# A change to a kernel

A Trainium2 kernel in Tile for eight cores. Each change is traced through the code before it is run; then its result is given, and at the end why.

## The inputs

From the reference program:

~~~python
kernel_name = 'mk_perceiver_d1_seqx_r2_06c047'
~~~

The reference program's inputs, by name, type and shape, before any split over the cores:

~~~text
x: bfloat16 [2, 128, 512]
ctx_1024: bfloat16 [2, 2048, 512]
L0_xattn_Wq: bfloat16 [512, 512]
L0_xattn_bq: bfloat16 [512]
L0_xattn_Wk: bfloat16 [512, 512]
L0_xattn_bk: bfloat16 [512]
L0_xattn_Wv: bfloat16 [512, 512]
L0_xattn_bv: bfloat16 [512]
L0_xattn_Wo: bfloat16 [512, 512]
L0_xattn_bo: bfloat16 [512]
L0_attn_wq: bfloat16 [512, 512]
L0_attn_bq: bfloat16 [512]
L0_attn_wk: bfloat16 [512, 512]
L0_attn_bk: bfloat16 [512]
L0_attn_wv: bfloat16 [512, 512]
L0_attn_bv: bfloat16 [512]
L0_attn_wo: bfloat16 [512, 512]
L0_attn_bo: bfloat16 [512]
L0_attn_gamma: bfloat16 [512]
L0_attn_beta: bfloat16 [512]
L0_ffn_W_router: bfloat16 [512, 4]
L0_ffn_W1: bfloat16 [4, 512, 2048]
L0_ffn_b1: bfloat16 [4, 2048]
L0_ffn_Wo: bfloat16 [2048, 512]
L0_ffn_bo: bfloat16 [512]
L0_ffn_ln_gamma: bfloat16 [512]
L0_ffn_ln_beta: bfloat16 [512]
~~~

## The kernel

This version passes the check below. Parts that the changes do not touch are left out, as marked.

~~~python
from contextlib import nullcontext
import numpy as np
import concourse.bass as bass
from concourse import mybir
BF = mybir.dt.bfloat16
F32 = mybir.dt.float32
I32 = mybir.dt.int32
U16 = mybir.dt.uint16
AF = mybir.ActivationFunctionType
OP = mybir.AluOpType
AX = mybir.AxisListType
SCALE = float(1.0 / np.sqrt(32.0))
L_LO, L_HI = 1e-20, 1e30
def input_shard_spec():
    m = ("core_a", "core_b", "hbm")
    return {
        "ctx_1024": ("core_a", ("core_b", "hbm"), None),
        "L0_ffn_W1": (None, None, m),
        "L0_ffn_b1": (None, m),
        "L0_ffn_Wo": (m, None),
    }
COLS = ["L0_xattn_bq", "L0_xattn_bk"]
ROWS = ["L0_xattn_bv", "L0_xattn_bo", "L0_attn_bq", "L0_attn_bk", "L0_attn_bv", "L0_attn_bo", "L0_attn_beta", "L0_ffn_bo",
        "L0_attn_gamma", "L0_ffn_ln_gamma", "L0_ffn_ln_beta"]
class Kern:
    def __init__(self, tc, ins, out, wp, psp, psl):
        self.tc, self.nc, self.ins, self.out = tc, tc.nc, ins, out
        self.wp, self.psp, self.psl = wp, psp, psl
        self.pre = ""
    def S(self, shape, dt=BF, name=None):
        return self.wp.tile(list(shape), dt, name=self.pre + name)
    def PB(self, shape, dt=F32):
        return self.psp.tile(list(shape), dt, name="p", tag="p")
    def PS(self, shape):
        return self.pss.tile(list(shape), F32, name="s", tag="s")
    def PQ(self, shape):
        return self.psq.tile(list(shape), F32, name="q", tag="q")
    def PL(self, shape):
        return self.psl.tile(list(shape), F32, name="l", tag="l")
    def loads(self):
        nc, ins, S = self.nc, self.ins, self.S
# ... lines 42 to 46 left out
        nc.gpsimd.affine_select(out=self.ident[:], in_=self.ident[:], compare_op=OP.is_equal, fill=0.0, base=0, pattern=[[-1, 128]], channel_multiplier=1)
        def view(key):
            return ins[key].rearrange("(k p) n -> p k n", p=128)
        def w512(name, key):
            t = S([128, 4, 512], name=name)
            nc.sync.dma_start(out=t[:], in_=view(key))
            return t
# ... lines 54 to 58 left out
        for i, key in enumerate(COLS):
# ... lines 60 to 63 left out
        self.wk, self.wq = S([128, 4, 512], name="wk"), S([128, 4, 512], name="wq")
        def half(t, key, h):
            nc.sync.dma_start(out=t[:, :, 256 * h:256 * h + 256], in_=view(key)[:, :, 256 * h:256 * h + 256])
        half(self.wk, "L0_xattn_Wk", 0)
        half(self.wq, "L0_xattn_Wq", 0)
        self.wv = w512("wv", "L0_xattn_Wv")
        half(self.wk, "L0_xattn_Wk", 1)
        half(self.wq, "L0_xattn_Wq", 1)
        rt = S([1, len(ROWS), 512], name="rowt")
        self.row = {}
        for i, key in enumerate(ROWS):
            nc.gpsimd.dma_start(out=rt[:, i, :], in_=ins[key].unsqueeze(0))
            self.row[key] = rt[:, i, :]
        self.rt = rt
        self.b1r = S([8, 128], name="b1r")
        nc.gpsimd.dma_start(out=self.b1r[:], in_=ins["L0_ffn_b1"].rearrange("e (m p) -> (e m) p", p=128))
        self.wrb = S([128, 4, 4], name="wrb")
        nc.gpsimd.dma_start(out=self.wrb[:], in_=ins["L0_ffn_W_router"].rearrange("(k p) e -> p k e", p=128))
        self.xwo = w512("xwo", "L0_xattn_Wo")
        self.xo = S([32, 512], name="xo")
        for b in range(2):
            nc.sync.dma_start(out=self.xo[16 * b:16 * b + 16, :], in_=ins["x"][b][bass.ds(pid * 16, 16), :])
        self.aw = [w512("a" + k, "L0_attn_" + k) for k in ("wq", "wk", "wv", "wo")]
        self.w1 = S([128, 16, 256], name="w1")
        w1v = ins["L0_ffn_W1"].rearrange("e h i -> (e h) i").rearrange("(ek p) i -> p ek i", p=128)
        nc.sync.dma_start(out=self.w1[:, 0:8], in_=w1v[:, 0:8])
        nc.sync.dma_start(out=self.w1[:, 8:16], in_=w1v[:, 8:16])
        self.fwo = S([128, 2, 512], name="fwo")
        nc.sync.dma_start(out=self.fwo[:], in_=ins["L0_ffn_Wo"].rearrange("(m p) n -> p m n", p=128))
        self.ones = S([128, 256], name="ones")
        nc.vector.memset(self.ones[:], 1.0)
        self.sel = S([128, 4, 8, 4], name="sel")
        nc.vector.memset(self.sel[:], 0.0)
        for hq in range(4):
            nc.vector.memset(self.sel[:, hq, :, hq:hq + 1], 1.0)
        self.lg = S([32, 8], F32, name="lg")
        nc.vector.memset(self.lg[:], -3.0e38)
# ... lines 101 to 103 left out
    def consts(self):
        nc, S = self.nc, self.S
# ... lines 106 to 112 left out
        bonesf = S([128, 4, 32], F32, name="bonesf")
        nc.vector.tensor_scalar(bonesf[:], fb, 1.0 / 512.0, None, OP.mult)
        self.bonesf = bonesf[:].rearrange("p r j -> p (r j)")
# ... lines 116 to 120 left out
        self.c512 = S([128, 128], name="c512")
        nc.gpsimd.memset(self.c512[:], 1.0 / 512.0)
        self.bsel = S([128, 4, 4, 32], name="bsel")
        nc.gpsimd.tensor_copy(self.bsel[:], iv[:, 0:4, :].unsqueeze(3).to_broadcast([128, 4, 4, 32]))
        self.sums = {k: S([128, n], F32, name="sum_" + k) for k, n in (("xwo", 4), ("awo", 4), ("fwo", 2))}
    def row_sums(self, key, w, ks):
        for k in ks:
            self.nc.vector.tensor_reduce(self.sums[key][:, k:k + 1], w[:, k, :], axis=AX.X, op=OP.add)
    def center(self, key, w, n):
        nc, S = self.nc, self.S
        nm = S([128, n], F32, name="nm_" + key)
        nc.vector.tensor_scalar(nm[:], self.sums[key][:], -1.0 / 512.0, None, OP.mult)
        wc = S([128, n, 512], name="c_" + key)
        for k in range(n):
            nc.vector.tensor_scalar(wc[:, k, :], w[:, k, :], nm[:, k:k + 1], None, OP.add)
        return wc
    def pk_rows(self, i0, n):
        t = self.PQ([128, n, 128])
        for q in range(4):
            self.nc.tensor.matmul(t[32 * q:32 * q + 32], lhsT=self.ones[0:1, 0:32], rhs=self.rt[:, i0:i0 + n, 128 * q:128 * q + 128],
                                  start=True, stop=True, tile_position=(0, 32 * q))
        return t
    def late_rows(self):
        nc, S = self.nc, self.S
        self.wr = S([128, 4, 4], F32, name="wr")
        nc.gpsimd.tensor_copy(self.wr[:], self.wrb[:])
        i0 = ROWS.index("L0_attn_bo")
        t = self.pk_rows(i0, 3)
        u = self.pk_rows(i0 + 3, 3)
        c3 = S([128, 3, 128], F32, name="pk_c")
        self.sb3 = S([128, 3], F32, name="pk_s")
        for i in range(3):
            nc.scalar.activation(c3[:, i], t[:, i], AF.Copy, accum_out=self.sb3[:, i:i + 1])
        d3 = S([128, 3, 128], F32, name="pk_d")
        nc.scalar.copy(d3[:], u[:])
        self.pk = {k: (c3 if i < 3 else d3)[:, i % 3] for i, k in enumerate(ROWS[i0:])}
    def late_consts(self):
        nc, S = self.nc, self.S
        pm = self.PB([128, 3])
        nc.tensor.matmul(pm[:], lhsT=self.bonesf, rhs=self.sb3[:], start=True, stop=True)
        self.mrow = S([128, 3], F32, name="pk_m")
        nc.vector.tensor_copy(self.mrow[:], pm[:])
        for i, key in enumerate(ROWS[-6:-3]):
            nc.gpsimd.tensor_scalar(self.pk[key], self.pk[key], self.mrow[:, i:i + 1], None, OP.subtract)
        pb = self.PB([128, 8], BF)
        nc.tensor.transpose(pb[:], self.b1r[:], self.ident[0:8, 0:8])
        self.b1c = S([128, 4, 2], F32, name="b1c")
        nc.vector.tensor_copy(self.b1c[:].rearrange("p e m -> p (e m)"), pb[:])
    def bv_cols(self):
        nc, S = self.nc, self.S
        pbv = self.PB([128, 4])
        for k in range(4):
            nc.tensor.matmul(pbv[:, k:k + 1], lhsT=self.row["L0_xattn_bv"][:, 128 * k:128 * k + 128], rhs=self.ones[0:1, 0:1], start=True, stop=True)
        self.bvT = S([128, 4, 32], name="bvT")
        nc.vector.tensor_copy(self.bvT[:], pbv[:].unsqueeze(2).to_broadcast([128, 4, 32]))
    def prep(self):
        nc, S = self.nc, self.S
        self.consts()
        self.cT = S([128, 4, 512], name="cT")
        self.xT = S([128, 4, 128], name="xT")
        self.bcol = S([128, 2, 4], F32, name="bcol")
        self.KT = S([128, 4, 512], name="KT")
        self.QT = S([128, 4, 128], name="QT")
        self.V = S([128, 4, 512], name="V")
    def trans_c(self, kc):
        nc = self.nc
        pt = self.PB([128, 4, 128], BF)
        for k in range(4):
            nc.tensor.transpose(pt[:, k, :], self.cn[:, kc, 128 * k:128 * k + 128], self.ident[:])
        (nc.vector.tensor_copy if kc % 2 else nc.scalar.copy)(self.cT[:, :, 128 * kc:128 * kc + 128], pt[:])
    def warm(self, n):
        t = self.PB([128, 512])
        for _ in range(n):
            self.nc.tensor.matmul(t[:], lhsT=self.dummy[:, 0:128], rhs=self.dummy[:], start=True, stop=True)
    def bias_cols(self):
        nc = self.nc
        pbc = self.PB([128, 8], BF)
        nc.tensor.transpose(pbc[:], self.brow[:], self.ident[0:8, 0:8])
        nc.vector.tensor_copy(self.bcol[:].rearrange("p a b -> p (a b)"), pbc[:])
    def ln_x_stats(self):
        nc, S = self.nc, self.S
        st = S([128, 6], F32, name="st")
        nc.vector.bn_stats(st[:], self.xn[:])
        self.mv = S([128, 2], F32, name="mv")
        nc.vector.bn_aggr(self.mv[:], st[:])
        self.rx = self.rsqrt(self.mv[:, 1:2], self.epsc[:, 0:1], "lx")
    def ln_x(self):
        self.xh = self.S([128, 512], name="xh")
        self.nc.vector.tensor_scalar(self.xh[:], self.xn[:], self.mv[:, 0:1], self.rx[:], OP.subtract, OP.mult)
    def trans_x(self):
        nc = self.nc
        pt = self.PB([128, 4, 128], BF)
        for k in range(4):
            nc.tensor.transpose(pt[:, k, :], self.xh[:, 128 * k:128 * k + 128], self.ident[:])
        nc.vector.tensor_copy(self.xT[:], pt[:])
    def proj_k(self, c, act=False):
        nc, mm = self.nc, self.nc.tensor.matmul
        pk = self.PB([128, 512])
        for k in range(4):
            mm(pk[:], lhsT=self.wk[:, k, 128 * c:128 * c + 128], rhs=self.cT[:, k, :], start=(k == 0), stop=(k == 3))
        if act:
            nc.scalar.activation(self.KT[:, c, :], pk[:], AF.Identity, bias=self.bcol[:, 1, c:c + 1])
        else:
            nc.vector.tensor_scalar(self.KT[:, c, :], pk[:], self.bcol[:, 1, c:c + 1], None, OP.add)
    def proj_q(self, c):
        nc, mm = self.nc, self.nc.tensor.matmul
        pq = self.PB([128, 128])
        for k in range(4):
            mm(pq[:], lhsT=self.wq[:, k, 128 * c:128 * c + 128], rhs=self.xT[:, k, :], start=(k == 0), stop=(k == 3))
        nc.vector.tensor_scalar(self.QT[:, c, :], pq[:], self.bcol[:, 0, c:c + 1], None, OP.add)
    def proj_v(self, kc):
        nc, mm = self.nc, self.nc.tensor.matmul
        pv = self.PB([128, 512])
        for k in range(4):
            mm(pv[:], lhsT=self.cT[:, k, 128 * kc:128 * kc + 128], rhs=self.wv[:, k, :], start=(k == 0), stop=(k == 3))
        nc.vector.tensor_copy(self.V[:, kc, :], pv[:])
    def scores(self, n):
        hq, rp = n // 2, n % 2
        t = self.PS([128, 2, 4, 128])
        for kc in range(4):
            for ri in range(2):
                r = 2 * rp + ri
                self.nc.tensor.matmul(t[:, ri, kc, :], lhsT=self.KT[32 * r:32 * r + 32, hq, 128 * kc:128 * kc + 128],
                                      rhs=self.QT[32 * r:32 * r + 32, hq, :], start=True, stop=True, tile_position=(32 * r, 0))
        return t
    def probs(self, n, mb):
        nc = self.nc
        hq, rp = n // 2, n % 2
        t = self.scores(n)
        pT = self.wp.tile([128, 2, 4, 128], BF, name=self.pre + "pT", bufs=2 if mb is not None else 8)
        if mb is None:
            nc.scalar.activation(pT[:], t[:], AF.Exp, scale=SCALE)
        else:
            sm = self.wp.tile([128, 2, 4, 128], F32, name="sm", bufs=1)
            for ri in range(2):
                for kc in range(4):
                    nc.vector.tensor_sub(sm[:, ri, kc, :], t[:, ri, kc, :], mb[:, 2 * rp + ri, hq, :])
            nc.scalar.activation(pT[:], sm[:], AF.Exp, scale=SCALE)
        return pT
    def av(self, hq, pts, pl, snd1):
        mm = self.nc.tensor.matmul
        po = self.PB([128, 128])
        for kc in range(4):
            for r in range(4):
                h = 4 * hq + r
                mm(po[32 * r:32 * r + 32, :], lhsT=self.V[:, kc, 32 * h:32 * h + 32], rhs=pts[r // 2][:, r % 2, kc, :],
                   start=(kc == 0), stop=(kc == 3), tile_position=(0, 32 * r))
        for kc in range(4):
            for r in range(4):
                mm(pl[32 * r:32 * r + 32, :], lhsT=self.sel[:, hq].rearrange("p a b -> p (a b)"), rhs=pts[r // 2][:, r % 2, kc, :],
                   start=(hq == 0 and kc == 0), stop=(hq == 3 and kc == 3), tile_position=(0, 32 * r))
        self.nc.vector.tensor_copy(snd1[:, :, 16 * hq:16 * hq + 16], po[:].rearrange("p (s t) -> p s t", s=8))
    def true_max(self, cc, sem, mxs, mxr):
        nc, S, PB, mm = self.nc, self.S, self.PB, self.nc.tensor.matmul
        mx = S([128, 4, 4], F32, name="mx")
        for rp in range(2):
            for hq in range(4):
                t = self.PS([128, 2, 512])
                for ri in range(2):
                    r = 2 * rp + ri
                    mm(t[:, ri, :], lhsT=self.QT[32 * r:32 * r + 32, hq, :], rhs=self.KT[32 * r:32 * r + 32, hq, :], start=True, stop=True, tile_position=(32 * r, 0))
                nc.vector.tensor_reduce(mx[:, 2 * rp:2 * rp + 2, hq], t[:], axis=AX.X, op=OP.max)
        nc.vector.tensor_copy(mxs[:], mx[:].rearrange("p a b -> p (a b)"))
        inc = cc.remote_dma_broadcast_einops(mxr[:], mxs[:], remote_sem=sem, repeat="R p f -> S p R f")
        cc.wait_inc(sem, inc, acquire=[mxr[:]])
        tab = np.where(np.arange(2)[:, None] == np.arange(8)[None, :] // 4, 0.0, -3.0e38).astype(np.float32)
        pen = S([128, 8], F32, name="pen")
        nc.sync.dma_start(out=pen[:], in_=nc.inline_tensor(tab, name="pen_tab")[bass.ds(nc.sync.partition_id() // 4, 1), :].to_broadcast([128, 8]))
        mw = S([128, 8, 16], F32, name="mw")
        nc.vector.tensor_tensor(mw[:], mxr[:], pen[:].unsqueeze(2).to_broadcast([128, 8, 16]), OP.add)
        mg = S([128, 16], name="mg")
        nc.vector.tensor_reduce(mg[:], mw[:].rearrange("p r f -> p f r"), axis=AX.X, op=OP.max)
        pm = PB([16, 128], BF)
        nc.tensor.transpose(pm[:], mg[:], self.ident[:])
        mgT = S([16, 128], name="mgT")
        nc.vector.tensor_copy(mgT[:], pm[:])
        md = nc.dram_tensor("mx_scratch", [16, 128], BF, kind="Internal")
        nc.sync.dma_start(out=md[:, :], in_=mgT[:])
        mb = S([128, 4, 4, 128], name="mb")
        nc.sync.dma_start(out=mb[:].rearrange("p r h q -> p (r h q)"), in_=md[:, :].rearrange("a b -> (a b)").unsqueeze(0).to_broadcast([128, 2048]))
        return mb
    def packed_mm(self, p, lhs, w, start, skip=False):
        for k in range(4):
            for n in range(4):
                self.nc.tensor.matmul(p[32 * n:32 * n + 32, :], lhsT=lhs[:, k, :], rhs=w[:, k, 128 * n:128 * n + 128],
                                      start=(start and k == 0), stop=(k == 3), tile_position=(0, 32 * n), skip_group_check=skip)
    def rsqrt(self, v, bias, name, n=1, scale=1.0):
        nc, S = self.nc, self.S
        ln = S([128, n], F32, name=name + "_l")
        nc.scalar.activation(ln[:], v, AF.Ln, bias=bias, scale=scale)
        rs = S([128, n], F32, name=name + "_r")
        nc.scalar.activation(rs[:], ln[:], AF.Exp, scale=-0.5)
        return rs
    def mean_mm(self, s):
        p = self.PB([128, s.shape[1]])
        self.nc.tensor.matmul(p[:], lhsT=self.bones, rhs=s, start=True, stop=True)
        return p
    def unsafe(self, l, shape, name):
        nc, S = self.nc, self.S
        t = S(shape, F32, name=name + "_t")
        nc.vector.tensor_scalar(t[:], l, L_LO, None, OP.is_ge)
        u = S(shape, F32, name=name + "_u")
        c = S([128, 1], F32, name=name + "_c")
        nc.vector.scalar_tensor_tensor(u[:], l, L_HI, t[:], OP.is_le, OP.mult, accum_out=c[:])
        return c
    def qkv_bias(self):
        ps = [self.PQ([128, 4, 32])[:] for _ in range(3)]
        for i in range(3):
            bias = self.row[["L0_attn_bq", "L0_attn_bk", "L0_attn_bv"][i]]
            for c in range(4):
                self.nc.tensor.matmul(ps[i][:, c, :], lhsT=bias[:, 128 * c:128 * c + 128], rhs=self.ones[0:1, 0:32], start=(c == 0), stop=False, skip_group_check=True)
        return ps
    def self_attn(self, h1T, ps, safe):
        nc, S, PB, mm, ident = self.nc, self.S, self.PB, self.nc.tensor.matmul, self.ident
        dst = []
        for i in range(3):
            p = ps[i]
            for c in range(4):
                for k in range(4):
                    mm(p[:, c, :], lhsT=self.aw[i][:, k, 128 * c:128 * c + 128], rhs=h1T[:, k, :], start=False, stop=(k == 3), skip_group_check=True)
            if i < 2:
                t = S([32, 4, 4, 8, 4], name=f"qk{i}")
                for r in range(4):
                    o = t[:, :, r].rearrange("d g i c -> d c g i")
                    src = p[32 * r:32 * r + 32].rearrange("p c (g i) -> p c g i", g=4)
                    (nc.scalar.copy if i else nc.vector.tensor_copy)(o, src)
            else:
                t = S([128, 4, 8, 4], name="vT")
                nc.vector.tensor_copy(t[:].rearrange("p g i c -> p c g i"), p.rearrange("p c (g i) -> p c g i", g=4))
            dst.append(t)
        if not safe:
            self.late_consts()
            self.row_sums("fwo", self.fwo, range(2))
        self.Ac = S([128, 128], F32, name="Ac")
        nc.gpsimd.tensor_add(self.Ac[:], self.xc[:], self.pk["L0_attn_beta"][:])
        self.a0 = S([128, 1], F32, name="a0")
        nc.gpsimd.tensor_sub(self.a0[:], self.mrow[:, 1:2], self.nm1[:])
        nc.scalar.activation(self.sqA[:], self.Ac[:], AF.Square, accum_out=self.sA[:])
        qs, ks = [t[:].rearrange("d g r i c -> d g (r i c)") for t in dst[:2]]
        vT = dst[2]
        Vt = S([128, 4, 32], name="Vt")
        nc.vector.transpose(Vt[:].rearrange("p g d -> p (g d)"), vT[:].rearrange("p g i c -> p (g i c)"))
        Vg = S([128, 4, 33], name="Vg")
        nc.gpsimd.memset(Vg[:, :, 32:33], 1.0)
        nc.gpsimd.tensor_copy(Vg[:, :, 0:32], Vt[:])
        PT = S([128, 4, 4, 32], name="PT")
        psc = PB([128, 4, 128])
        if not safe:
            for g in range(4):
                mm(psc[:, g, :], lhsT=ks[:, g, :], rhs=qs[:, g, :], start=True, stop=True, tile_position=(0, 0))
            nc.scalar.activation(PT[:].rearrange("p g r x -> p (g r x)"), psc[:].rearrange("p g x -> p (g x)"), AF.Exp, scale=SCALE)
        else:
            for g in range(4):
                mm(psc[:, g, :], lhsT=qs[:, g, :], rhs=ks[:, g, :], start=True, stop=True, tile_position=(0, 0))
            m2 = S([128, 4], F32, name="m2")
            nc.vector.tensor_reduce(m2[:], psc[:], axis=AX.X, op=OP.max)
            nm2 = S([128, 4], F32, name="nm2")
            nc.vector.tensor_scalar(nm2[:], m2[:], -SCALE, None, OP.mult)
            P2 = S([128, 4, 128], name="P2")
            for g in range(4):
                nc.scalar.activation(P2[:, g, :], psc[:, g, :], AF.Exp, bias=nm2[:, g:g + 1], scale=SCALE)
            ppt = PB([128, 4, 128], BF)
            for g in range(4):
                nc.tensor.transpose(ppt[:, g, :], P2[:, g, :], ident[:])
            nc.vector.tensor_copy(PT[:].rearrange("p g r x -> p g (r x)"), ppt[:])
        pA = PB([128, 1])
        mm(pA[:], lhsT=self.bonesf, rhs=self.sA[:], start=True, stop=True)
        self.va = S([128, 2], F32, name="va")
        nc.vector.tensor_copy(self.va[:, 0:1], pA[:])
        nc.vector.tensor_scalar(self.va[:, 1:2], pA[:], 1e-5, None, OP.add)
        pc = PB([128, 4, 33])
        for g in range(4):
            mm(pc[:, g, :], lhsT=PT[:, g].rearrange("p r x -> p (r x)"), rhs=Vg[:, g, :], start=True, stop=True)
        rec = S([128, 4, 1], F32, name="rec2")
        nc.vector.reciprocal(rec[:], pc[:, :, 32:33])
        C = S([128, 4, 32], name="C")
        nc.vector.tensor_tensor(C[:], pc[:, :, 0:32], rec[:].to_broadcast([128, 4, 32]), OP.mult)
        CT = S([128, 4, 8, 4], name="CT")
        nc.vector.transpose(CT[:].rearrange("p g i c -> p (g i c)"), C[:].rearrange("p g d -> p (g d)"))
        cnt = None if safe else self.unsafe(pc[:, :, 32:33], [128, 4, 1], "k2")
        return CT[:].rearrange("p g i c -> p c (g i)"), cnt
    def run(self, cc, sems, buf, safe):
        with self.tc.psum_pool(name=self.pre + "ps", bufs=2) as self.pss:
            inc = self.cross(cc, sems, buf, safe)
        with self.tc.psum_pool(name=self.pre + "pq", bufs=4) as self.psq:
            return self.rest(cc, sems, buf, safe, inc)
    def cross(self, cc, sems, buf, safe):
        nc, S, PB, mm, ident = self.nc, self.S, self.PB, self.nc.tensor.matmul, self.ident
        mb = self.true_max(cc, sems[5], buf["mxs"], buf["mxr"]) if safe else None
        snd1, rcv1 = buf["snd1"], buf["rcv1"]
        pl = self.PL([128, 128])
        if safe:
            for hq in range(4):
                self.av(hq, [self.probs(2 * hq + i, mb) for i in range(2)], pl, snd1)
        else:
            self.warm(5)
            for kc in range(2):
                self.trans_c(kc)
            self.warm(1)
            for kc in range(2, 4):
                self.trans_c(kc)
            self.bias_cols()
            self.ln_x_stats()
            self.ln_x()
            self.proj_k(0, True)
            self.proj_k(1, True)
            self.trans_x()
            self.proj_q(0)
            self.proj_q(1)
            P = {}
            def s(n):
                P[n] = self.probs(n, None)
            def av(hq):
                self.av(hq, [P[2 * hq], P[2 * hq + 1]], pl, snd1)
            s(0)
            s(1)
            self.proj_v(0)
            self.proj_v(1)
            s(2)
            self.proj_v(2)
            self.proj_k(2)
            s(3)
            self.proj_v(3)
            self.proj_q(2)
            av(0)
            s(4)
            self.row_sums("xwo", self.xwo, range(2))
            self.proj_k(3)
            s(5)
            self.proj_q(3)
            self.row_sums("xwo", self.xwo, range(2, 4))
            av(1)
            s(6)
            self.row_sums("awo", self.aw[3], range(2))
            s(7)
            av(2)
            self.row_sums("awo", self.aw[3], range(2, 4))
            av(3)
        nc.scalar.copy(snd1[:, :, 64:80], pl[:].rearrange("p (s t) -> p s t", s=8))
        return cc.remote_dma_broadcast_einops(rcv1[:], snd1[:], remote_sem=sems[0], rearrange="R p S f -> S p R f")
    def rest(self, cc, sems, buf, safe, inc):
        nc, S, PB, mm, ident = self.nc, self.S, self.PB, self.nc.tensor.matmul, self.ident
        rcv1 = buf["rcv1"]
        if not safe:
            self.bv_cols()
            self.wm = S([128, 4], name="wm")
            nc.gpsimd.tensor_scalar(self.wm[:], self.sums["xwo"][:], 1.0 / 512.0, None, OP.mult)
        p1 = self.PL([128, 128])
        for n in range(4):
            mm(p1[32 * n:32 * n + 32, :], lhsT=ident[0:32, 0:32], rhs=self.xo[:, 128 * n:128 * n + 128], start=True, stop=False, tile_position=(0, 32 * n))
        for n in range(4):
            mm(p1[32 * n:32 * n + 32, :], lhsT=self.ones[0:1, 0:32], rhs=self.row["L0_xattn_bo"][:, 128 * n:128 * n + 128], start=False, stop=False, tile_position=(0, 32 * n))
        self.packed_mm(p1, self.bvT, self.xwo, False)
        sb = S([128, 1], F32, name="sb")
        junk = S([128, 128], F32, name="junk")
# ... lines 476 to 480 left out
        cc.wait_inc(sems[0], inc, acquire=[rcv1[:]])
# ... lines 482 to 491 left out
        for hq in range(4):
# ... lines 493 to 499 left out
        self.packed_mm(p1, oT, self.xwo, False, skip=True)
# ... lines 501 to 514 left out
        pt = PB([128, 4, 32], BF)
        nc.tensor.transpose(pt[:].rearrange("p k t -> p (k t)"), xcb[:], ident[:])
        r1 = self.rsqrt(pv1[:], self.epsc[:, 0:1], "l1", 33)
        h1T = S([128, 4, 32], name="h1T")
        nc.vector.tensor_tensor(h1T[:], pt[:], r1[:, 0:32].unsqueeze(1).to_broadcast([128, 4, 32]), OP.mult)
        xc = S([128, 128], F32, name="xc")
        nc.vector.tensor_scalar(xc[:], p1[:], nm1[:], None, OP.add)
        if not safe:
            self.awoc = self.center("awo", self.aw[3], 4)
            self.late_rows()
        self.xc, self.nm1 = xc, nm1
        self.sqA = S([128, 128], F32, name="sqA")
        self.sA = S([128, 1], F32, name="sA")
        C2, c2 = self.self_attn(h1T, ps, safe)
        pk = self.pk
        h1r = S([128, 128], F32, name="h1r")
        nc.gpsimd.tensor_scalar(h1r[:], xc[:], r1[:, 32:33], None, OP.mult)
        nc.gpsimd.tensor_add(h1r[:], h1r[:], pk["L0_attn_bo"][:])
        p3 = PB([128, 128])
        self.packed_mm(p3, C2, self.awoc, True)
        y1 = S([128, 128], F32, name="y1")
        nc.vector.tensor_add(y1[:], p3[:], h1r[:])
        st3 = S([128, 1], name="st3")
        st4 = S([128, 3], name="st4")
        Z = S([128, 128], F32, name="Z")
        sq3 = S([128, 128], F32, name="sq3")
        jz = S([128, 2, 128], F32, name="jz")
        with nc.allow_low_precision(reason="row-part sums of a layer norm"):
            nc.scalar.activation(sq3[:], y1[:], AF.Square, accum_out=st3[:])
            nc.vector.scalar_tensor_tensor(Z[:], y1[:], 1.0, pk["L0_attn_gamma"][:], OP.mult, OP.mult, accum_out=st4[:, 0:1])
            nc.vector.scalar_tensor_tensor(jz[:, 0], Z[:], 1.0, Z[:], OP.mult, OP.mult, accum_out=st4[:, 1:2])
            nc.vector.scalar_tensor_tensor(jz[:, 1], Z[:], 1.0, self.Ac[:], OP.mult, OP.mult, accum_out=st4[:, 2:3])
        r3 = self.rsqrt(self.mean_mm(st3[:])[:], self.epsc[:, 0:1], "l2")
        pz = self.mean_mm(st4[:])
        self.warm(6)
        vz = S([128, 1], F32, name="vz")
        nc.vector.tensor_scalar(vz[:], pz[:, 0:1], pz[:, 0:1], pz[:, 1:2], OP.mult, OP.subtract)
        cz = S([128, 1], F32, name="cz")
        nc.vector.tensor_scalar(cz[:], pz[:, 2:3], -2.0, None, OP.mult)
        qz = S([128, 1], F32, name="qz")
        nc.vector.tensor_scalar(qz[:], vz[:], r3[:], cz[:], OP.mult, OP.add)
        qv = S([128, 1], F32, name="qv")
        nc.vector.tensor_scalar(qv[:], qz[:], r3[:], self.va[:, 0:1], OP.mult, OP.min)
        r4 = self.rsqrt(qv[:], self.va[:, 1:2], "l3", scale=-1.0)
        x2 = S([128, 128], F32, name="x2")
        nc.vector.scalar_tensor_tensor(x2[:], Z[:], r3[:], self.Ac[:], OP.mult, OP.add)
        m4 = S([128, 1], F32, name="m4")
        nc.vector.tensor_scalar(m4[:], pz[:, 0:1], r3[:], None, OP.mult)
        h2b = S([128, 128], name="h2b")
        nc.vector.tensor_scalar(h2b[:], x2[:], m4[:], r4[:], OP.subtract, OP.mult)
        pth = PB([128, 128], BF)
        nc.tensor.transpose(pth[:], h2b[:], ident[:])
        snd2, rcv2 = buf["snd2"], buf["rcv2"]
        nc.vector.tensor_copy(snd2[:], pth[:])
        self.warm(2)
        inc = cc.remote_dma_broadcast_einops(rcv2[:], snd2[:], remote_sem=sems[1], repeat="R p f -> S p R f")
        cc.wait_inc(sems[1], inc, acquire=[rcv2[:]])
        h2 = S([128, 128], F32, name="h2")
        nc.vector.tensor_scalar(h2[:], x2[:], m4[:], r4[:], OP.subtract, OP.mult)
        ph = PB([128, 4, 32])
        nc.tensor.transpose(ph[:].rearrange("p k t -> p (k t)"), h2[:], self.identf)
        h2T = S([128, 4, 32], F32, name="h2T")
        nc.scalar.copy(h2T[:], ph[:])
        self.tc.keep_in_program_order(nc.scalar.preload_act_table(AF.Gelu))
        h2r = S([128, 128], F32, name="h2r")
        nc.gpsimd.tensor_add(h2r[:], h2[:], pk["L0_ffn_bo"][:])
        x2r = S([128, 128], F32, name="x2r")
        nc.gpsimd.tensor_scalar(x2r[:], x2[:], self.a0[:], None, OP.add)
        nc.gpsimd.tensor_add(x2r[:], x2r[:], pk["L0_ffn_ln_beta"][:])
        self.warm(1)
        def hidden(m, e):
            ph = PB([128, 256]) if e and not m else self.PQ([128, 256])
            for k in range(4):
                mm(ph[:], lhsT=self.w1[:, 4 * e + k, 128 * m:128 * m + 128], rhs=rcv2[:, :, 32 * k:32 * k + 32], start=(k == 0), stop=(k == 3))
            if e == 0:
                nc.scalar.activation(iT[:, m, :], ph[:], AF.Gelu, bias=self.b1c[:, e, m:m + 1])
            else:
                nc.scalar.activation(ph[:], ph[:], AF.Gelu, bias=self.b1c[:, e, m:m + 1])
            return ph
# ... lines 594 to 606 left out
        iT = S([128, 2, 256], name="iT")
        hidden(0, 0)
        hid1 = hidden(0, 1)
        pix = self.PL([128, 40])
        mm(pix[:, 0:32], lhsT=self.ones[0:32, 0:128], rhs=dg[:], start=True, stop=True, tile_position=(0, 0))
        snd2b, rcv2b = buf["snd2b"], buf["rcv2b"]
        if not safe:
            cs = S([128, 1], name="cs")
            nc.vector.tensor_scalar(cs[:], c1[:], c2[:], -36.0, OP.add, OP.add)
            mm(pix[:, 32:33], lhsT=self.ones[:, 0:128], rhs=cs[:], start=True, stop=True)
            nc.vector.tensor_copy(snd2b[:, 0:33], pix[:, 0:33])
        else:
            nc.vector.tensor_copy(snd2b[:, 0:32], pix[:, 0:32])
        inc = cc.remote_dma_broadcast_einops(rcv2b[:], snd2b[:], remote_sem=sems[2], repeat="R p f -> S p R f")
        cc.wait_inc(sems[2], inc, acquire=[rcv2b[:]])
        flag = None
        if not safe:
            fs = S([128, 1], F32, name="fs")
            nc.vector.tensor_reduce(fs[:], rcv2b[:, :, 32:33].rearrange("p r o -> p (r o)"), axis=AX.X, op=OP.add)
            flag = S([128, 1], I32, name="flag")
            nc.vector.tensor_scalar(flag[:], fs[:], -0.5, None, OP.is_lt)
        if not safe:
            self.fwoc = self.center("fwo", self.fwo, 2)
        msk = S([128, 4, 256], U16, name="msk")
        for e in range(1, 4):
            nc.vector.tensor_scalar(msk[:, e].rearrange("p (r t) -> p r t", r=8), rcv2b[:, :, 0:32], float(e), None, OP.is_equal)
        for m in range(2):
            for e in range(4):
                if m or e > 1:
                    ph = hidden(m, e)
                elif e == 1:
                    ph = hid1
                if e:
                    nc.vector.copy_predicated(iT[:, m, :], msk[:, e], ph[:])
        snd3, rcv3 = buf["snd3"], buf["rcv3"]
        for qt in range(4):
            py = PB([128, 2, 128]) if qt else self.PL([128, 2, 128])
            for m in range(2):
                for i in range(2):
                    s = 2 * qt + i
                    for n in range(4):
                        mm(py[32 * n:32 * n + 32, i, :], lhsT=iT[:, m, 32 * s:32 * s + 32], rhs=self.fwoc[:, m, 128 * n:128 * n + 128],
                           start=(m == 0 and i == 0), stop=(m == 1), tile_position=(0, 32 * n), skip_group_check=True)
            (nc.vector.tensor_copy if qt % 2 else nc.scalar.copy)(snd3[:, 2 * qt:2 * qt + 2, :], py[:])
        self.warm(4)
        self.tc.keep_in_program_order(nc.scalar.preload_act_table_set("natural_log_exp_and_others"))
        inc = cc.remote_dma_broadcast_einops(rcv3[:], snd3[:], remote_sem=sems[3], rearrange="R p S f -> S p R f")
        cc.wait_inc(sems[3], inc, acquire=[rcv3[:]])
        py = PB([128, 128])
        for R in range(8):
            mm(py[:], lhsT=ident[:], rhs=rcv3[:, R, :], start=(R == 0), stop=(R == 7))
        y2 = S([128, 128], F32, name="y2")
        nc.vector.tensor_add(y2[:], py[:], h2r[:])
        st5 = S([128, 1], name="st5")
        with nc.allow_low_precision(reason="row-part sums of a layer norm"):
            nc.vector.scalar_tensor_tensor(junk[:], y2[:], 1.0, y2[:], OP.mult, OP.mult, accum_out=st5[:])
        r5 = self.rsqrt(self.mean_mm(st5[:])[:], self.epsc[:, 1:2], "l4")
        z2 = S([128, 128], F32, name="z2")
# ... lines 665 to 667 left out
        inc = cc.remote_dma_broadcast_einops(rcv4[:], snd4[:], remote_sem=sems[4], repeat="R (n t) f -> S t R n f", sizes={"n": 4})
        cc.wait_inc(sems[4], inc, acquire=[rcv4[:]])
# ... lines 670 to 673 left out
    def buffers(self, safe):
        S = self.S
        b = {}
        shapes = dict(snd1=[128, 8, 80], rcv1=[128, 8, 80], snd2=[128, 128], rcv2=[128, 8, 128], snd2b=[128, 40], rcv2b=[128, 8, 40],
                      snd3=[128, 8, 128], rcv3=[128, 8, 128], snd4=[128, 128], rcv4=[32, 8, 4, 128])
        if safe:
            shapes.update(mxs=[128, 16], mxr=[128, 8, 16])
        for k, s in shapes.items():
            b[k] = S(s, name=k)
        self.nc.gpsimd.memset(b["snd2b"][:, 32:40], 0.0)
        return b
def kernel(tc, ins, outs):
    nc = tc.nc
    G = [list(range(8))]
# ... lines 688 to 692 left out
    ):
        K = Kern(tc, ins, outs[0][:], wp, psp, psl)
        buf = K.buffers(False)
        K.loads()
        K.prep()
        with tc.collective(replica_groups=G, sems=5, shared_outs=[buf[k][:] for k in buf if k[0] == "r"]) as cc:
            E = mybir.EngineType
# ... lines 700 to 708 left out
~~~

## The check

Each version is built for the chip and then run in the instruction-level simulator with its race detector on. The run must end, and the outputs must be finite and agree with the reference within bounds. A version can fail by a data race, a semaphore race, a deadlock, NaN or inf, wrong values, a read of memory that it has not written, or a refusal by the build. The simulator fills memory that was never written with NaN and refuses most reads of bytes that still belong to an earlier tile. Tile gives a tile its slot at its first write; tiles of one tag take their slots in the order in which the code first writes them, while other ready work may be reordered; a deadlock over slots is found when the kernel is built. The race detector takes semaphore waits and drains, with what follows from them, as order. Queue order serves between TensorE's matmuls and transposes, except in the row-tile case below; on another engine it does not order a compute instruction's write after an earlier compute instruction's read, whatever the distance. It also counts as data races, when nothing orders them, two engines on one PSUM bank and 32-partition quadrant, reads included; two matmuls from different row tiles of one tiling mode into one bank and quadrant; and two Pool instructions in which different Q7 cores both read or both write the same 16 partitions, the cores being counted from each operand's start partition. A wait on an engine's compute instruction covers its earlier compute instructions. Most reads of SBUF or PSUM bytes last written under another tensor's name are refused, padding included.

## Change 1, to the kernel above

~~~diff
--- before.py
+++ after.py
@@ -83,7 +83,8 @@
         self.xo = S([32, 512], name="xo")
         for b in range(2):
             nc.sync.dma_start(out=self.xo[16 * b:16 * b + 16, :], in_=ins["x"][b][bass.ds(pid * 16, 16), :])
-        self.aw = [w512("a" + k, "L0_attn_" + k) for k in ("wq", "wk", "wv", "wo")]
+        aw = {k: w512("a" + k, "L0_attn_" + k) for k in ("wo", "wq", "wk", "wv")}
+        self.aw = [aw[k] for k in ("wq", "wk", "wv", "wo")]
         self.w1 = S([128, 16, 256], name="w1")
         w1v = ins["L0_ffn_W1"].rearrange("e h i -> (e h) i").rearrange("(ek p) i -> p ek i", p=128)
         nc.sync.dma_start(out=self.w1[:, 0:8], in_=w1v[:, 0:8])
@@ -134,8 +135,8 @@
         for k in range(n):
             nc.vector.tensor_scalar(wc[:, k, :], w[:, k, :], nm[:, k:k + 1], None, OP.add)
         return wc
-    def pk_rows(self, i0, n):
-        t = self.PQ([128, n, 128])
+    def pk_rows(self, i0, n, pool=None):
+        t = (pool or self.PQ)([128, n, 128])
         for q in range(4):
             self.nc.tensor.matmul(t[32 * q:32 * q + 32], lhsT=self.ones[0:1, 0:32], rhs=self.rt[:, i0:i0 + n, 128 * q:128 * q + 128],
                                   start=True, stop=True, tile_position=(0, 32 * q))
@@ -146,7 +147,7 @@
         nc.gpsimd.tensor_copy(self.wr[:], self.wrb[:])
         i0 = ROWS.index("L0_attn_bo")
         t = self.pk_rows(i0, 3)
-        u = self.pk_rows(i0 + 3, 3)
+        u = self.pk_rows(i0 + 3, 3, self.PB)
         c3 = S([128, 3, 128], F32, name="pk_c")
         self.sb3 = S([128, 3], F32, name="pk_s")
         for i in range(3):
@@ -160,7 +161,7 @@
         nc.tensor.matmul(pm[:], lhsT=self.bonesf, rhs=self.sb3[:], start=True, stop=True)
         self.mrow = S([128, 3], F32, name="pk_m")
         nc.vector.tensor_copy(self.mrow[:], pm[:])
-        for i, key in enumerate(ROWS[-6:-3]):
+        for i, key in ((1, "L0_attn_beta"), (0, "L0_attn_bo"), (2, "L0_ffn_bo")):
             nc.gpsimd.tensor_scalar(self.pk[key], self.pk[key], self.mrow[:, i:i + 1], None, OP.subtract)
         pb = self.PB([128, 8], BF)
         nc.tensor.transpose(pb[:], self.b1r[:], self.ident[0:8, 0:8])
@@ -187,7 +188,7 @@
         pt = self.PB([128, 4, 128], BF)
         for k in range(4):
             nc.tensor.transpose(pt[:, k, :], self.cn[:, kc, 128 * k:128 * k + 128], self.ident[:])
-        (nc.vector.tensor_copy if kc % 2 else nc.scalar.copy)(self.cT[:, :, 128 * kc:128 * kc + 128], pt[:])
+        (nc.vector.tensor_copy if kc == 1 else nc.scalar.copy)(self.cT[:, :, 128 * kc:128 * kc + 128], pt[:])
     def warm(self, n):
         t = self.PB([128, 512])
         for _ in range(n):
@@ -235,41 +236,47 @@
             mm(pv[:], lhsT=self.cT[:, k, 128 * kc:128 * kc + 128], rhs=self.wv[:, k, :], start=(k == 0), stop=(k == 3))
         nc.vector.tensor_copy(self.V[:, kc, :], pv[:])
     def scores(self, n):
-        hq, rp = n // 2, n % 2
-        t = self.PS([128, 2, 4, 128])
-        for kc in range(4):
-            for ri in range(2):
-                r = 2 * rp + ri
-                self.nc.tensor.matmul(t[:, ri, kc, :], lhsT=self.KT[32 * r:32 * r + 32, hq, 128 * kc:128 * kc + 128],
+        hq, kp = n // 2, n % 2
+        t = self.PS([128, 4, 2, 128])
+        for kk in range(2):
+            kc = 2 * kp + kk
+            for r in range(4):
+                self.nc.tensor.matmul(t[:, r, kk, :], lhsT=self.KT[32 * r:32 * r + 32, hq, 128 * kc:128 * kc + 128],
                                       rhs=self.QT[32 * r:32 * r + 32, hq, :], start=True, stop=True, tile_position=(32 * r, 0))
         return t
     def probs(self, n, mb):
         nc = self.nc
-        hq, rp = n // 2, n % 2
+        hq = n // 2
         t = self.scores(n)
-        pT = self.wp.tile([128, 2, 4, 128], BF, name=self.pre + "pT", bufs=2 if mb is not None else 8)
+        pT = self.wp.tile([128, 4, 2, 128], BF, name=self.pre + "pT", bufs=2 if mb is not None else 8)
         if mb is None:
             nc.scalar.activation(pT[:], t[:], AF.Exp, scale=SCALE)
         else:
-            sm = self.wp.tile([128, 2, 4, 128], F32, name="sm", bufs=1)
-            for ri in range(2):
-                for kc in range(4):
-                    nc.vector.tensor_sub(sm[:, ri, kc, :], t[:, ri, kc, :], mb[:, 2 * rp + ri, hq, :])
+            sm = self.wp.tile([128, 4, 2, 128], F32, name="sm", bufs=1)
+            for r in range(4):
+                for kk in range(2):
+                    nc.vector.tensor_sub(sm[:, r, kk, :], t[:, r, kk, :], mb[:, r, hq, :])
             nc.scalar.activation(pT[:], sm[:], AF.Exp, scale=SCALE)
         return pT
-    def av(self, hq, pts, pl, snd1):
+    def av(self, n, pT, pl, snd1):
         mm = self.nc.tensor.matmul
-        po = self.PB([128, 128])
-        for kc in range(4):
+        hq, kp = n // 2, n % 2
+        if kp == 0:
+            self.po = self.PB([128, 128])
+        po = self.po
+        for kk in range(2):
+            kc = 2 * kp + kk
             for r in range(4):
                 h = 4 * hq + r
-                mm(po[32 * r:32 * r + 32, :], lhsT=self.V[:, kc, 32 * h:32 * h + 32], rhs=pts[r // 2][:, r % 2, kc, :],
+                mm(po[32 * r:32 * r + 32, :], lhsT=self.V[:, kc, 32 * h:32 * h + 32], rhs=pT[:, r, kk, :],
                    start=(kc == 0), stop=(kc == 3), tile_position=(0, 32 * r))
-        for kc in range(4):
+        for kk in range(2):
+            kc = 2 * kp + kk
             for r in range(4):
-                mm(pl[32 * r:32 * r + 32, :], lhsT=self.sel[:, hq].rearrange("p a b -> p (a b)"), rhs=pts[r // 2][:, r % 2, kc, :],
+                mm(pl[32 * r:32 * r + 32, :], lhsT=self.sel[:, hq].rearrange("p a b -> p (a b)"), rhs=pT[:, r, kk, :],
                    start=(hq == 0 and kc == 0), stop=(hq == 3 and kc == 3), tile_position=(0, 32 * r))
-        self.nc.vector.tensor_copy(snd1[:, :, 16 * hq:16 * hq + 16], po[:].rearrange("p (s t) -> p s t", s=8))
+        if kp == 1:
+            self.nc.vector.tensor_copy(snd1[:, :, 16 * hq:16 * hq + 16], po[:].rearrange("p (s t) -> p s t", s=8))
     def true_max(self, cc, sem, mxs, mxr):
         nc, S, PB, mm = self.nc, self.S, self.PB, self.nc.tensor.matmul
         mx = S([128, 4, 4], F32, name="mx")
@@ -350,19 +357,19 @@
             dst.append(t)
         if not safe:
             self.late_consts()
-            self.row_sums("fwo", self.fwo, range(2))
         self.Ac = S([128, 128], F32, name="Ac")
         nc.gpsimd.tensor_add(self.Ac[:], self.xc[:], self.pk["L0_attn_beta"][:])
         self.a0 = S([128, 1], F32, name="a0")
         nc.gpsimd.tensor_sub(self.a0[:], self.mrow[:, 1:2], self.nm1[:])
-        nc.scalar.activation(self.sqA[:], self.Ac[:], AF.Square, accum_out=self.sA[:])
         qs, ks = [t[:].rearrange("d g r i c -> d g (r i c)") for t in dst[:2]]
         vT = dst[2]
         Vt = S([128, 4, 32], name="Vt")
         nc.vector.transpose(Vt[:].rearrange("p g d -> p (g d)"), vT[:].rearrange("p g i c -> p (g i c)"))
         Vg = S([128, 4, 33], name="Vg")
         nc.gpsimd.memset(Vg[:, :, 32:33], 1.0)
-        nc.gpsimd.tensor_copy(Vg[:, :, 0:32], Vt[:])
+        nc.vector.tensor_copy(Vg[:, :, 0:32], Vt[:])
+        if not safe:
+            self.row_sums("fwo", self.fwo, range(2))
         PT = S([128, 4, 4, 32], name="PT")
         psc = PB([128, 4, 128])
         if not safe:
@@ -383,11 +390,7 @@
             for g in range(4):
                 nc.tensor.transpose(ppt[:, g, :], P2[:, g, :], ident[:])
             nc.vector.tensor_copy(PT[:].rearrange("p g r x -> p g (r x)"), ppt[:])
-        pA = PB([128, 1])
-        mm(pA[:], lhsT=self.bonesf, rhs=self.sA[:], start=True, stop=True)
-        self.va = S([128, 2], F32, name="va")
-        nc.vector.tensor_copy(self.va[:, 0:1], pA[:])
-        nc.vector.tensor_scalar(self.va[:, 1:2], pA[:], 1e-5, None, OP.add)
+        nc.scalar.activation(self.sqA[:], self.Ac[:], AF.Square, accum_out=self.sA[:])
         pc = PB([128, 4, 33])
         for g in range(4):
             mm(pc[:, g, :], lhsT=PT[:, g].rearrange("p r x -> p (r x)"), rhs=Vg[:, g, :], start=True, stop=True)
@@ -410,52 +413,47 @@
         snd1, rcv1 = buf["snd1"], buf["rcv1"]
         pl = self.PL([128, 128])
         if safe:
-            for hq in range(4):
-                self.av(hq, [self.probs(2 * hq + i, mb) for i in range(2)], pl, snd1)
+            for n in range(8):
+                self.av(n, self.probs(n, mb), pl, snd1)
         else:
             self.warm(5)
-            for kc in range(2):
+            for kc in range(3):
                 self.trans_c(kc)
-            self.warm(1)
-            for kc in range(2, 4):
-                self.trans_c(kc)
+            self.ln_x_stats()
+            self.trans_c(3)
             self.bias_cols()
-            self.ln_x_stats()
+            self.proj_k(0, True)
             self.ln_x()
-            self.proj_k(0, True)
             self.proj_k(1, True)
             self.trans_x()
             self.proj_q(0)
             self.proj_q(1)
             P = {}
-            def s(n):
-                P[n] = self.probs(n, None)
-            def av(hq):
-                self.av(hq, [P[2 * hq], P[2 * hq + 1]], pl, snd1)
-            s(0)
-            s(1)
+            def s(*ns):
+                for n in ns:
+                    P[n] = self.probs(n, None)
+            def av(*ns):
+                for n in ns:
+                    self.av(n, P[n], pl, snd1)
+            s(0, 1)
             self.proj_v(0)
             self.proj_v(1)
-            s(2)
+            self.proj_k(2)
+            self.proj_q(2)
+            s(2, 3)
+            self.row_sums("xwo", self.xwo, range(2))
             self.proj_v(2)
-            self.proj_k(2)
-            s(3)
             self.proj_v(3)
-            self.proj_q(2)
-            av(0)
-            s(4)
-            self.row_sums("xwo", self.xwo, range(2))
+            s(4, 5)
+            self.row_sums("xwo", self.xwo, range(2, 4))
             self.proj_k(3)
-            s(5)
             self.proj_q(3)
-            self.row_sums("xwo", self.xwo, range(2, 4))
-            av(1)
-            s(6)
+            av(0, 1)
+            s(6, 7)
             self.row_sums("awo", self.aw[3], range(2))
-            s(7)
-            av(2)
+            av(2, 3)
             self.row_sums("awo", self.aw[3], range(2, 4))
-            av(3)
+            av(4, 5, 6, 7)
         nc.scalar.copy(snd1[:, :, 64:80], pl[:].rearrange("p (s t) -> p s t", s=8))
         return cc.remote_dma_broadcast_einops(rcv1[:], snd1[:], remote_sem=sems[0], rearrange="R p S f -> S p R f")
     def rest(self, cc, sems, buf, safe, inc):
@@ -532,8 +530,11 @@
         nc.gpsimd.tensor_add(h1r[:], h1r[:], pk["L0_attn_bo"][:])
         p3 = PB([128, 128])
         self.packed_mm(p3, C2, self.awoc, True)
+        pA = PB([128, 1])
+        mm(pA[:], lhsT=self.bonesf, rhs=self.sA[:], start=True, stop=True)
         y1 = S([128, 128], F32, name="y1")
         nc.vector.tensor_add(y1[:], p3[:], h1r[:])
+        self.va = S([128, 2], F32, name="va")
         st3 = S([128, 1], name="st3")
         st4 = S([128, 3], name="st4")
         Z = S([128, 128], F32, name="Z")
@@ -544,6 +545,8 @@
             nc.vector.scalar_tensor_tensor(Z[:], y1[:], 1.0, pk["L0_attn_gamma"][:], OP.mult, OP.mult, accum_out=st4[:, 0:1])
             nc.vector.scalar_tensor_tensor(jz[:, 0], Z[:], 1.0, Z[:], OP.mult, OP.mult, accum_out=st4[:, 1:2])
             nc.vector.scalar_tensor_tensor(jz[:, 1], Z[:], 1.0, self.Ac[:], OP.mult, OP.mult, accum_out=st4[:, 2:3])
+        nc.vector.tensor_copy(self.va[:, 0:1], pA[:])
+        nc.vector.tensor_scalar(self.va[:, 1:2], pA[:], 1e-5, None, OP.add)
         r3 = self.rsqrt(self.mean_mm(st3[:])[:], self.epsc[:, 0:1], "l2")
         pz = self.mean_mm(st4[:])
         self.warm(6)
@@ -571,6 +574,8 @@
         cc.wait_inc(sems[1], inc, acquire=[rcv2[:]])
         h2 = S([128, 128], F32, name="h2")
         nc.vector.tensor_scalar(h2[:], x2[:], m4[:], r4[:], OP.subtract, OP.mult)
+        if not safe:
+            self.fwoc = self.center("fwo", self.fwo, 2)
         ph = PB([128, 4, 32])
         nc.tensor.transpose(ph[:].rearrange("p k t -> p (k t)"), h2[:], self.identf)
         h2T = S([128, 4, 32], F32, name="h2T")
@@ -625,8 +630,6 @@
             nc.vector.tensor_reduce(fs[:], rcv2b[:, :, 32:33].rearrange("p r o -> p (r o)"), axis=AX.X, op=OP.add)
             flag = S([128, 1], I32, name="flag")
             nc.vector.tensor_scalar(flag[:], fs[:], -0.5, None, OP.is_lt)
-        if not safe:
-            self.fwoc = self.center("fwo", self.fwo, 2)
         msk = S([128, 4, 256], U16, name="msk")
         for e in range(1, 4):
             nc.vector.tensor_scalar(msk[:, e].rearrange("p (r t) -> p r t", r=8), rcv2b[:, :, 0:32], float(e), None, OP.is_equal)
@@ -639,15 +642,16 @@
                 if e:
                     nc.vector.copy_predicated(iT[:, m, :], msk[:, e], ph[:])
         snd3, rcv3 = buf["snd3"], buf["rcv3"]
-        for qt in range(4):
-            py = PB([128, 2, 128]) if qt else self.PL([128, 2, 128])
-            for m in range(2):
+        pys = [PB([128, 2, 128]) if qt else self.PL([128, 2, 128]) for qt in range(4)]
+        for m in range(2):
+            for qt in range(4):
                 for i in range(2):
                     s = 2 * qt + i
                     for n in range(4):
-                        mm(py[32 * n:32 * n + 32, i, :], lhsT=iT[:, m, 32 * s:32 * s + 32], rhs=self.fwoc[:, m, 128 * n:128 * n + 128],
+                        mm(pys[qt][32 * n:32 * n + 32, i, :], lhsT=iT[:, m, 32 * s:32 * s + 32], rhs=self.fwoc[:, m, 128 * n:128 * n + 128],
                            start=(m == 0 and i == 0), stop=(m == 1), tile_position=(0, 32 * n), skip_group_check=True)
-            (nc.vector.tensor_copy if qt % 2 else nc.scalar.copy)(snd3[:, 2 * qt:2 * qt + 2, :], py[:])
+        for qt in range(4):
+            (nc.vector.tensor_copy if qt % 2 else nc.scalar.copy)(snd3[:, 2 * qt:2 * qt + 2, :], pys[qt][:])
         self.warm(4)
         self.tc.keep_in_program_order(nc.scalar.preload_act_table_set("natural_log_exp_and_others"))
         inc = cc.remote_dma_broadcast_einops(rcv3[:], snd3[:], remote_sem=sems[3], rearrange="R p S f -> S p R f")
~~~

### Trace

1. Hunks in order.
- loads: the `aw` weights are loaded with "wo" first, and the list is rebuilt in its old order.
- `pk_rows` gains a `pool` argument; in `late_rows`, `u` moves from tag "q" to tag "p".
- `late_consts`: the three subtractions run in the order 1, 0, 2.
- `trans_c`: kc = 3 copies on ScalarE instead of VectorE.
- `scores`: tile tag "s" goes from [128, 2, 4, 128] to [128, 4, 2, 128], and one call now covers four row tiles and two key chunks.
- `probs`: pT and sm take the same new shape.
- `av`: split in two halves per hq, with `self.po` kept between them.
- `self_attn`: row_sums of fwo, the Square and the Vg copy move; pA and va leave.
- `cross`: the order of calls changes.
- `rest`: pA and va arrive, `center("fwo")` moves earlier, and four `pys` are open at once.

2. loads. `self.aw = [aw[k] for k in ("wq", "wk", "wv", "wo")]` restores the indices, so `self.aw[3]` is still wo. Each tile is written by its own DMA under its own name. Nothing is lost here.

3. `late_rows`. `u` is [128, 3, 128] F32, 1536 bytes, which fits one 2 KiB bank of tag "p". Its four matmuls use `tile_position=(0, 32 * q)`: one row tile, four separate quadrants. `nc.scalar.copy(d3[:], u[:])` reads u and frees it.

4. `late_consts`. The keys map to ROWS[-6:-3] = bo, beta, ffn_bo? ROWS from "L0_attn_bo" runs attn_bo, attn_beta, ffn_bo, then the gammas and ln_beta. Indices 0, 1, 2 match the new pairs, so only the order differs.

5. `trans_c`. ScalarE may read PSUM and write SBUF in bf16, so the operand is legal. Each kc writes its own 128 columns of cT.

6. `scores`: in which bank does each matmul land? The tile holds 4·2·128 fp32 = 4096 bytes per partition, two banks. The strides are r: 256 elements = 1024 bytes, and kk: 128 elements = 512 bytes. So t[:, 0] covers bytes 0 to 1023, t[:, 1] 1024 to 2047, t[:, 2] 2048 to 3071, and t[:, 3] 3072 to 4095. Row tiles 0 and 1 share the first bank, and row tiles 2 and 3 share the second.

In the old shape t[:, ri, kc, :] had an ri stride of 4·128·4 = 2048 bytes, so ri = 0 and ri = 1 each had a bank of their own.

7. First trips of the new loop, n = 0 (hq 0, kp 0), kk = 0, kc = 0:
- r = 0: lhsT is KT[0:32, 0, 0:128], tile_position (0, 0), out bytes 0 to 511 of the first bank, all 128 partitions.
- r = 1: lhsT is KT[32:64, 0, 0:128], tile_position (32, 0), out bytes 1024 to 1535 of the same bank, all four quadrants.
- r = 2 and r = 3: the same pairing in the second bank.

At kk = 1, r = 0 returns to the first bank at bytes 512 to 1023, and r = 1 follows at 1536. The last trip, n = 7, does the same in its slot. K is 32 and M is 128 throughout, so all are one tiling mode.

8. Does anything order r = 0 before r = 1? Both are TensorE instructions, back to back. No wait stands between them, since neither reads what another engine produced after the first. The Trainium skill's PSUM page states that different row tiles cannot access one PSUM bank at the same time, that software must synchronise them, and that such a pair raises a collision error or leaves wrong sums. The check's detector says queue order serves between TensorE instructions except across row tiles of one tiling mode writing one bank and quadrant. Tile leaves such a pair to queue order, so it adds no semaphore.

Could the disjoint columns save it? No: the same skill page counts the bank and quadrant, not the address. So this is an unordered pair in each trip, met at the first `scores(0)`.

9. Could the slot padding separate the r blocks? Padding is applied to the whole tile; inside it `t[:, r, kk, :]` follows the shape, and `activation(pT[:], t[:], ...)` reads it contiguously. No gap arises.

10. `probs` and `av` indices. pT[:, r, kk] holds key chunk 2·kp + kk for row r, and `av` reads `rhs=pT[:, r, kk, :]` with V at the same kc. po gets start at kc = 0 (kp 0) and stop at kc = 3 (kp 1); each r is its own quadrant. For hq 0, n = 0 and 1 run in succession, and po is copied at kp = 1, before the next hq allocates. pl starts only at hq 0, kc 0. The values would be right.

11. Order in `cross`. s(2, 3) needs KT and QT column 1, written by proj_k(1) and proj_q(1). s(4, 5) needs column 2, written by proj_k(2) and proj_q(2) beforehand. s(6, 7) follows proj_k(3) and proj_q(3). av(0, 1) needs V 0 to 3, and all four proj_v precede it. Eight pT slots hold P[0..7]. `row_sums` over xwo and awo cover all of their columns.

12. `self_attn`. The Vg copy on VectorE writes columns 0 to 31, and the gpsimd memset writes column 32; both are SBUF, and the pc matmul waits on both. `sA` is written by Square before pA reads it in `rest`. va is filled before `qv` and `r4` use it.

13. `center("fwo")` now runs after the rcv2 wait. Its sums were written in `self_attn`, and its readers come later.

14. `pys`. Three "p" tiles and one "l" tile are open together. The "ps" pool needs 2·2 banks out of 8, leaving four for psp and psl; their bufs stand in a left-out part of `kernel`. Three "p" slots would suffice. The split is not printed, so no finding rests on it. In each bank start falls on m = 0, i = 0, and i = 1 finds clear bits and overwrites; the single row tile keeps queue order.

15. Weighing. The certain fault is in `scores`: row tiles 0 and 1 write one bank and the same quadrants with no order, as do 2 and 3, on every schedule and from the first call. The only other open point is the unseen slot count behind `pys`, which would show as a build deadlock if "p" had two slots; nothing printed supports that. The forecast is a data race on a PSUM bank.

Verdict before the run: it fails with a data race (chance of passing: 3 in 100).

### Result

The version failed with a data race.

~~~text
concourse.bass_interp.WorkerRaceCondition: Worker process crashed during simulation: 1 (exit code 1), 2 (exit code 1), 3 (exit code 1), 4 (exit code 1), 5 (exit code 1), 6 (exit code 1), 7 (exit code 1), 8 (exit code 1)
Worker 1 raised bass_rust.PsumBankConflict: PSUM bank conflict (core 0): PE WRITE(s_290) and the earlier PE WRITE(s_290) both use PSUM bank 4, partitions 0-31, and nothing orders them: the earlier instruction is PE instruction #86 and engine PE is only synchronized with PE instructions through #76. PSUM collision: two Tensor Engine matmuls from different row tiles (stationary operands at SBUF partitions 0 and 32, tiling mode 32x128) write the same PSUM bank quadrant (partitions 0-127 and 0-127) without ordering. The PE array runs different row tiles of one tiling mode concurrently; on trn2 thi [cut]
Prior Instruction I-291 :  PE Matmult wait:S[DVE_88]>=21 out=[dt.float32@s_290_set:[[1024, 128], [1, 128]]] in=[dt.bfloat16@QT_206_set:[[512, 32], [1, 128]], dt.bfloat16@KT_205_set:[[2048, 32], [1, 128]]] start_tensor_calc=True stop_tensor_calc=True tile_size=(32, 128) tile_position=(0, 0) ldweights=False  layer=timed_kernel
Current Instruction I-292 :  PE Matmult out=[dt.float32@s_290_set+256:[[1024, 128], [1, 128]]] in=[dt.bfloat16@QT_206_set+16384:[[512, 32], [1, 128]], dt.bfloat16@KT_205_set+65536:[[2048, 32], [1, 128]]] start_tensor_calc=True stop_tensor_calc=True tile_size=(32, 128) tile_position=(32, 0) ldweights=False  layer=timed_kernel
Prior Instruction Traceback:
File "kernel.py", line 705, in kernel
flag = K.run(cc, cc.sems, buf, False)
File "kernel.py", line 407, in run
inc = self.cross(cc, sems, buf, safe)
File "kernel.py", line 438, in cross
s(0, 1)
File "kernel.py", line 434, in s
~~~

## Trying a fix

Steps 6 to 8 found this fault: I-291 is r = 0, `tile_position=(0, 0)`, and I-292 is r = 1, at +256 elements, 1024 bytes on, in bank 4. The first `scores` call reaches both. Each row tile needs its own bank.

~~~diff
--- before.py
+++ after.py
@@ -236,11 +236,12 @@
             mm(pv[:], lhsT=self.cT[:, k, 128 * kc:128 * kc + 128], rhs=self.wv[:, k, :], start=(k == 0), stop=(k == 3))
         nc.vector.tensor_copy(self.V[:, kc, :], pv[:])
-    def scores(self, n):
+    def scores(self, n, rp):
         hq, kp = n // 2, n % 2
-        t = self.PS([128, 4, 2, 128])
+        t = self.PS([128, 2, 4, 128])
         for kk in range(2):
             kc = 2 * kp + kk
-            for r in range(4):
-                self.nc.tensor.matmul(t[:, r, kk, :], lhsT=self.KT[32 * r:32 * r + 32, hq, 128 * kc:128 * kc + 128],
+            for ri in range(2):
+                r = 2 * rp + ri
+                self.nc.tensor.matmul(t[:, ri, kk, :], lhsT=self.KT[32 * r:32 * r + 32, hq, 128 * kc:128 * kc + 128],
                                       rhs=self.QT[32 * r:32 * r + 32, hq, :], start=True, stop=True, tile_position=(32 * r, 0))
         return t
@@ -248,13 +249,17 @@
         nc = self.nc
         hq = n // 2
-        t = self.scores(n)
         pT = self.wp.tile([128, 4, 2, 128], BF, name=self.pre + "pT", bufs=2 if mb is not None else 8)
         if mb is None:
-            nc.scalar.activation(pT[:], t[:], AF.Exp, scale=SCALE)
+            for rp in range(2):
+                t = self.scores(n, rp)
+                nc.scalar.activation(pT[:, 2 * rp:2 * rp + 2], t[:, :, 0:2, :], AF.Exp, scale=SCALE)
         else:
             sm = self.wp.tile([128, 4, 2, 128], F32, name="sm", bufs=1)
-            for r in range(4):
-                for kk in range(2):
-                    nc.vector.tensor_sub(sm[:, r, kk, :], t[:, r, kk, :], mb[:, r, hq, :])
+            for rp in range(2):
+                t = self.scores(n, rp)
+                for ri in range(2):
+                    r = 2 * rp + ri
+                    for kk in range(2):
+                        nc.vector.tensor_sub(sm[:, r, kk, :], t[:, ri, kk, :], mb[:, r, hq, :])
             nc.scalar.activation(pT[:], sm[:], AF.Exp, scale=SCALE)
         return pT
~~~

The ri stride is again 2048 bytes, so the two row tiles of a call write different banks, and a reused slot waits for its reader. The tile stays at two banks and the pool at four; only the written half of each bank is read. pT keeps its shape, so `av` keeps its split. Risks are slot rotation through the two "s" slots and a hidden shortage of "p" slots at `pys`, whose count is not printed. Chance of passing: 84 in 100.

The patched version passed the check.

The pass confirms that the data race is gone and that the "p" slots suffice for `pys`; the patched version was not run on a chip. The patch cures the fault and keeps the key-chunk halves and the split `av`. It gives up the single Exp over a half in the fast path, and each half now takes both "s" slots, so two complete halves' scores no longer stand in PSUM together. Half of every bank stays unused.

## Why change 1 failed

The deciding rule is in the check and on the Trainium skill's PSUM page: queue order does not serve between different row tiles of one tiling mode writing one bank and quadrant, and disjoint columns do not help.

Before the change, `[128, 2, 4, 128]` gave each `ri` 2048 bytes, a bank of its own.

A chip would be harmed too: the skill page measured error 1004 at four or more fp32 columns per matmul, and these write 128.

The trace in hindsight. Steps 6 to 8 decided it. Step 13 holds for the written order only: `cc.wait_inc` executes nothing, and `center` reads no acquired buffer, so it does not wait for `rcv2`. Step 14 names the wrong pool: `rest` runs inside the "pq" pool with `bufs=4`, after the "ps" pool has closed; one bank for each of its slots gives the same count of four. The build deadlock that steps 14 and 15 left open did not occur: a deadlock over slots is found when the kernel is built, the failing version reached the simulator, and the patched version, with `pys` unchanged, passed.

To carry over. When a PSUM tile's dimensions are permuted under matmuls from different row tiles of one tiling mode, recompute the byte stride of the row-tile index: each row tile needs its own 2 KiB bank where the outputs share a quadrant and nothing orders the matmuls.
